# A change to a kernel

A Trainium2 kernel in raw Bass. Each change is traced through the code before it is run; then its result is given, and at the end why.

## The inputs

The reference program's inputs, by name, type and shape:

~~~text
x: float32 [12500, 64]
src: int32 [400000]
dst: int32 [400000]
edge_type_64: int32 [400000]
edge_weight1: float32 [400000, 1]
L0_gnn_W1: float32 [128, 64]
L0_gnn_b1: float32 [64]
L0_gnn_W2: float32 [64, 64]
L0_gnn_b2: float32 [64]
L0_gnn_Wg: float32 [64, 64]
L0_gnn_bg: float32 [64]
L1_gnn_W_attn: float32 [64, 128]
L1_gnn_b_attn: float32 [64]
L1_gnn_w_out: float32 [64]
L2_gnn_W1: float32 [64, 64]
L2_gnn_as1: float32 [64]
L2_gnn_ad1: float32 [64]
L2_gnn_b1: float32 [64]
L2_gnn_bn_gamma: float32 [64]
L2_gnn_bn_beta: float32 [64]
L2_gnn_bn_mean: float32 [64]
L2_gnn_bn_var: float32 [64]
L2_gnn_W2: float32 [64, 64]
L2_gnn_as2: float32 [64]
L2_gnn_ad2: float32 [64]
L2_gnn_b2: float32 [64]
L3_gnn_basis: float32 [64, 64, 64]
L3_gnn_comp: float32 [64, 64]
L3_gnn_bias: float32 [64]
L3_gnn_res_w: float32 [64, 64]
L3_gnn_res_b: float32 [64]
L3_gnn_gamma: float32 [64]
L3_gnn_beta: float32 [64]
~~~

## The kernel

This version passes the check below. Parts that the changes do not touch are left out, as marked.

~~~python
from contextlib import ExitStack, contextmanager
# ... lines 2 to 7 stand in the diff
AX = mybir.AxisListType.X
P = 128
N = 12500
E = 400000
D = 64
R = 64
K = -(-N // P)
NP = P * K
L = E // P
T = 25
CH = L // T
RING = 3
# ... lines 20 to 23 left out
NSMP = L // T
# ... lines 25 to 32 left out
HALF = PART // 2
# ... lines 34 to 37 left out
def chunk_loop(eng, body):
    for j in range(HEAD):
        body(j, j % RING, j // RING)
    with eng.Fori(0, OUTER) as i:
        for v in range(RING):
            j = HEAD + v
            body(i * RING + j, j % RING, i + j // RING)
def since(j, first):
    return not isinstance(j, int) or j >= first
class Steps:
    def __init__(self, eng, sem):
        self.eng, self.sem, self.base, self.j, self.per, self.k = eng, sem, 0, None, 0, 0
    def chunk(self, j, per):
        if self.j is None:
            self.base += self.k
        self.j, self.per, self.k = j, per, 0
    def end_chunk(self):
        assert self.k == self.per, (self.k, self.per)
    def end_loop(self, chunks):
        self.base, self.j, self.k = self.base + chunks * self.per, None, 0
    def __call__(self, ins):
        self.k += 1
        ins.then_inc(self.sem, 1)
        value = self.base + self.k if self.j is None else self.j * self.per + (self.base + self.k)
        self.eng.wait_ge(self.sem, value)
def hold(eng, sem, value):
    eng.wait_ge(sem, value)
    eng.nop(nofuse=True)
def bc(ap, axis, shape):
    return ap.unsqueeze(axis).to_broadcast(shape)
def program(nc, x, src, dst, ety, ew, W, out):
    dram = lambda name, shape, dt=F32: nc.dram_tensor(name, shape, dt, kind="Internal").ap()
# ... lines 70 to 72 left out
    idx3_d = dram("idx3_d", [P, L], I32)
# ... lines 74 to 76 left out
    firstad_d = dram("firstad_d", [E, 1])
# ... lines 78 to 81 left out
    wr_d = dram("wr_d", [R, D * D])
    y_d = dram("y_d", [NP * R, D])
# ... lines 84 to 89 left out
    with ctx:
        ctx.enter_context(nc.allow_non_contiguous_dma(reason="columns of one element per partition"))
        def sb(c, name, shape, dt=F32):
            return c.enter_context(nc.sbuf_tensor(name, shape, dt))
# ... lines 94 to 103 left out
        def sem(name):
            scopes[-1].append(nc.alloc_semaphore(name))
            return scopes[-1][-1]
        def pool_dma_sem(name):
            return ctx.enter_context(nc.semaphore(name))
        bank = [ctx.enter_context(nc.psum_tensor(f"bank{i}", [P, 512], F32)) for i in range(8)]
        x_sb = sb(ctx, "x_sb", [P, K, D])
        ident = sb(ctx, "ident", [P, P])
# ... lines 112 to 114 left out
        cont = sb(ctx, "cont", [P, L])
# ... lines 116 to 125 left out
        with phase() as c:
            dst_i = sb(c, "dst_i", [P, L], I32)
            dstf = sb(c, "dstf", [P, L])
            prev0_i = sb(c, "prev0_i", [P, 1], I32)
            prev0 = sb(c, "prev0", [P, 1])
            src_i = sb(c, "src_i", [P, L], I32)
            ety_i = sb(c, "ety_i", [P, L], I32)
            zeros = sb(c, "zeros", [P, 6435])
# ... lines 134 to 146 left out
            lastq = sb(c, "lastq", [P, 1])
            valid = sb(c, "valid", [P, 1])
            trash_i = sb(c, "trash_i", [P, 1], I32)
            s_x0, s_x, s_dst, s_src, s_zero, s_iota, s_mask = (sem(n) for n in (
# ... lines 151 to 159 stand in the diff
            def _(sp):
                sp.dma_start(dst_i[:, :], dst_c).then_inc(s_dst, 16)
                sp.wait_ge(s_iota, 1)
                sp.dma_start(prev0_i[1:P, :], dst_c[0:P - 1, L - 1:L]).then_inc(s_dst, 16)
# ... lines 164 to 167 left out
                sp.wait_ge(s_i3, 1)
                sp.dma_start(idx3_d[:, :], src_i[:, :]).then_inc(s_i3d, 16)
                sp.wait_ge(s_st, 1)
                sp.dma_start(start_d.rearrange("(p k) f -> p (k f)", k=K), start[:, :]).then_inc(s_std, 16)
                sp.wait_ge(s_std, 16)
                sp.dma_start(end[0:P - 1, K - 1:K], start_d.rearrange("(p k) f -> p (k f)", k=K)[1:P, 0:1])\
                    .then_inc(s_en, 16)
                sp.wait_ge(s_la, 1)
                sp.dma_start(nodes(last_d), last_i[:, :]).then_inc(s_lad, 16)
                sp.wait_ge(s_i3d, 16)
            @block.scalar
            def _(act):
                xv = x_sb[:, :, :].rearrange("p k f -> p (k f)")
# ... lines 181 to 184 left out
                act.dma_start(xv[126:127, :], rows(126, 127)).then_inc(s_x, 16)
                rest = N - 127 * K
                act.dma_start(xv[127:128, 0:rest * D],
                              x[127 * K:N, :].rearrange("(p k) f -> p (k f)", k=rest)).then_inc(s_x, 16)
# ... lines 189 to 198 stand in the diff
                step = Steps(pool, s_mask)
                pool.iota(nid_i[:, :], [[1, K]], base=0, channel_multiplier=K)
                pool.iota(hi_i[:, :], [[0, 1]], base=L, channel_multiplier=L)
                pool.iota(trash_i[:, :], [[0, 1]], base=NP, channel_multiplier=1)
                pool.memset(prev0_i[:, :], -1).then_inc(s_iota, 1)
                step(pool.memset(ident[:, :], 0.0))
# ... lines 205 to 207 left out
                step(pool.affine_select(out=ident[:, :], in_=ident[:, :], compare_op=ALU.not_equal, fill=1.0,
# ... lines 209 to 214 left out
                for a in range(ACCS):
                    pool.dma_start(acc_d[a].rearrange("(p q) f -> p (q f)", p=P), zeros[:, :])\
                        .then_inc(acc_landed[a], 16)
                pool.wait_ge(s_smpd, 16)
                pool.wait_ge(s_b1, 1)
                for k in range(K):
                    pool.indirect_dma_start(
                        out=big[:, k * NSMP:(k + 1) * NSMP], out_offset=None, in_=smp_d,
                        in_offset=bass.IndirectOffsetOnAxis(ap=blk_i[:, k:k + 1], axis=0)).then_inc(s_g1, 16)
                pool.wait_ge(s_b2, 1)
                runs = dst.rearrange("(a b) -> a b", b=T)
                bigi = big[:, :].bitcast(I32)
                for k in range(K):
                    pool.indirect_dma_start(
                        out=bigi[:, k * T:(k + 1) * T], out_offset=None, in_=runs,
                        in_offset=bass.IndirectOffsetOnAxis(ap=blk_i[:, k:k + 1], axis=0)).then_inc(s_g2, 16)
                pool.wait_ge(s_lad, 16)
                pool.indirect_dma_start(
                    out=lastq_i[:, :], out_offset=None, in_=last_d,
                    in_offset=bass.IndirectOffsetOnAxis(ap=dst_i[:, 0:1], axis=0)).then_inc(s_lq, 16)
# ... lines 235 to 237 left out
            def _(pe):
                pe.wait_ge(s_cast, 1)
                pe.wait_ge(s_mask, 7)
                pe.matmul(bank[0][:, 0:P], lhsT=dstf[:, 0:1].to_broadcast([P, P]), rhs=ident[:, :],
                          start=True, stop=True)
                pe.matmul(bank[1][:, 0:P], lhsT=dstf[:, L - 1:L].to_broadcast([P, P]), rhs=ident[:, :],
                          start=True, stop=True).then_inc(s_row, 1)
            @block.vector
            def _(dve):
                step = Steps(dve, sem("order_setup"))
                dve.memset(x_sb[:, :, :], 0.0).then_inc(s_x0, 1)
                dve.memset(zeros[:, :], 0.0).then_inc(s_zero, 1)
                dve.wait_ge(s_dst, 32)
                step(dve.tensor_copy(dstf[:, :], dst_i[:, :]))
                step(dve.tensor_copy(smp[:, :], dstf[:, 0:L:T]))
# ... lines 253 to 256 left out
                step(dve.tensor_tensor(cont[:, 1:L], dstf[:, 1:L], dstf[:, 0:L - 1], ALU.is_equal))
# ... lines 258 to 267 left out
                step(dve.tensor_scalar(blk[:, :], cnt[:, :], 1.0, 0.0, ALU.subtract, ALU.max))
                dve.tensor_copy(blk_i[:, :], blk[:, :]).then_inc(s_b1, 1)
# ... lines 270 to 273 left out
                step(dve.tensor_scalar(cnt[:, :], cnt[:, :], 1.0, 0.0, ALU.subtract, ALU.max))
                step(dve.scalar_tensor_tensor(blk[:, :], blk[:, :], float(NSMP), cnt[:, :], ALU.mult, ALU.add))
                dve.tensor_copy(blk_i[:, :], blk[:, :]).then_inc(s_b2, 1)
# ... lines 277 to 279 left out
                dve.scalar_tensor_tensor(src_i[:, :], src_i[:, :], float(R), ety_i[:, :], ALU.mult, ALU.add)\
                    .then_inc(s_i3, 1)
# ... lines 282 to 289 left out
                dve.tensor_copy(end[:, 0:K - 1], start[:, 1:K]).then_inc(s_st, 1)
                dve.wait_ge(s_en, 16)
                dve.wait_ge(s_st, 1)
                step(dve.tensor_tensor(nonempty[:, :], end[:, :], start[:, :], ALU.is_gt))
                step(dve.tensor_scalar(end[:, :], end[:, :], 1.0, 0.0, ALU.subtract, ALU.max))
                dve.tensor_copy(last_i[:, :], end[:, :]).then_inc(s_la, 1)
# ... lines 296 to 304 left out
        def projection(tag, c, h_in, w, bias, cols, tab, off):
            xT = [sb(c, f"{tag}_xT{b}", [D, 2, HALF // 2 * P]) for b in range(2)]
            s_t, s_cp, s_mm, s_o = (sem(f"{tag}_{n}") for n in ("turned", "turn_copied", "multiplied", "put"))
            per_bank = 512 // cols
            def turn(pe, g):
# ... lines 310 to 312 left out
                for u in range((k1 - k0) // 2):
                    last = pe.transpose(bank[g % 2][:, u * P:(u + 1) * P],
                                        h_in[:, k0 + 2 * u:k0 + 2 * u + 2, :].rearrange("p k f -> p (k f)"),
                                        ident[:, :])
                last.then_inc(s_t, 1)
            def copy(act, g):
                k0, k1 = HALVES[g]
                n = (k1 - k0) // 2 * P
                act.wait_ge(s_t, g + 1)
                if g >= 2:
                    act.wait_ge(s_mm, g - 1)
                act.activation(xT[g % 2][:, 0, 0:n], bank[g % 2][0:D, 0:n], ACT.Copy)
                act.activation(xT[g % 2][:, 1, 0:n], bank[g % 2][D:2 * D, 0:n], ACT.Copy).then_inc(s_cp, 1)
            def multiply(pe, g):
# ... lines 327 to 330 left out
                for k in range(k1 - k0):
                    o = bank[2 + 2 * (g % 2) + k // per_bank]
                    last = pe.matmul(o[:, k % per_bank * cols:(k % per_bank + 1) * cols],
                                     lhsT=xT[g % 2][:, k % 2, k // 2 * P:(k // 2 + 1) * P], rhs=w,
                                     start=True, stop=True)
                last.then_inc(s_mm, 1)
            def put(dve, step, g):
                k0, k1 = HALVES[g]
                dve.wait_ge(s_mm, g + 1)
                for n, k in enumerate(range(k0, k1, per_bank)):
# ... lines 341 to 344 left out
        def halves(q):
            return [g for g, (k, _) in enumerate(HALVES) if PARTS[q][0] <= k < PARTS[q][1]]
        def node_block(tag, collect=None, load=None, update=None, act_update=None, norm=False, proj=None):
            with phase() as c:
# ... lines 349 to 351 left out
                s_x, s_cen, s_sq, s_var, s_std, s_tab = (sem(f"{tag}_{n}") for n in (
# ... lines 353 to 358 left out
                def _(pool):
                    if collect is not None:
                        for q, (k0, k1) in enumerate(PARTS):
                            for k in range(k0, k1):
                                pool.indirect_dma_start(
                                    out=collect[:, k, :], out_offset=None, in_=state_d,
                                    in_offset=bass.IndirectOffsetOnAxis(ap=last_i[:, k:k + 1], axis=0))\
                                    .then_inc(s_all[q], 16)
                    if proj:
                        target, source = proj["scatter"]
                        for g, (k0, k1) in enumerate(HALVES):
                            pool.wait_ge(s_o, g + 1)
                            for k in range(k0, k1):
                                pool.indirect_dma_start(
                                    out=target, out_offset=bass.IndirectOffsetOnAxis(ap=first_i[:, k:k + 1], axis=0),
# ... lines 374 to 377 left out
                        pool.indirect_dma_start(
                            out=head[:, :], out_offset=None, in_=head_table,
                            in_offset=bass.IndirectOffsetOnAxis(ap=head_i[:, 0:1], axis=0)).then_inc(s_sc, 16)
# ... lines 381 to 402 left out
                def _(pe):
                    if proj:
                        for q in range(len(PARTS)):
                            pe.wait_ge(s_x, q + 1)
                            for g in halves(q):
                                turn(pe, g)
                            for g in halves(q):
                                multiply(pe, g)
                @block.scalar
                def _(act):
                    for q, (k0, k1) in enumerate(PARTS):
                        if act_update:
                            act_update(act, q, k0, k1)
                        if norm:
                            act.wait_ge(s_cen, q + 1)
                            act.activation(sq[:, 0:k1 - k0, :], x_sb[:, k0:k1, :], ACT.Square).then_inc(s_sq, 1)
                            act.wait_ge(s_var, q + 1)
                            act.activation(m[:, k0:k1], m[:, k0:k1], ACT.Sqrt).then_inc(s_std, 1)
                        if proj:
                            for g in halves(q):
                                copy(act, g)
                @block.vector
                def _(dve):
                    step = Steps(dve, sem(f"order_{tag}"))
# ... lines 427 to 433 left out
                    for q, (k0, k1) in enumerate(PARTS):
                        xq, mq = x_sb[:, k0:k1, :], m[:, k0:k1]
# ... lines 436 to 440 left out
                        if norm:
                            step(dve.tensor_reduce(mq, xq, AX, ALU.add))
                            step(dve.tensor_scalar(mq, mq, 1.0 / D, None, ALU.mult))
                            dve.tensor_tensor(xq, xq, bc(mq, 2, wide), ALU.subtract).then_inc(s_cen, 1)
# ... lines 445 to 449 left out
                            dve.wait_ge(s_std, q + 1)
# ... lines 451 to 456 left out
        def layernorm(dve, act, step, sq, m, s_var, s_std, part):
            if part == "act":
                act.wait_ge(s_var, 1)
                act.activation(m[:, :], m[:, :], ACT.Sqrt).then_inc(s_std, 1)
                return
            step(dve.tensor_reduce(m[:, :], x_sb[:, :, :], AX, ALU.add))
            step(dve.tensor_scalar(m[:, :], m[:, :], 1.0 / D, None, ALU.mult))
            step(dve.tensor_tensor(x_sb[:, :, :], x_sb[:, :, :], bc(m[:, :], 2, [P, K, D]), ALU.subtract))
            step(dve.tensor_tensor(sq, x_sb[:, :, :], x_sb[:, :, :], ALU.mult))
            step(dve.tensor_reduce(m[:, :], sq, AX, ALU.add))
            dve.tensor_scalar(m[:, :], m[:, :], 1.0 / D, LN_EPS, ALU.mult, ALU.add).then_inc(s_var, 1)
            dve.wait_ge(s_std, 1)
            step(dve.reciprocal(m[:, :], m[:, :]))
            step(dve.tensor_tensor(x_sb[:, :, :], x_sb[:, :, :], bc(m[:, :], 2, [P, K, D]), ALU.mult))
# ... lines 471 to 475 left out
        with phase() as c:
# ... lines 477 to 480 left out
            s_w, s_bz, s_t, s_tc, s_g = (sem(f"l0w_{n}") for n in ("loaded", "cleared", "turned", "copied", "product"))
            block = c.enter_context(nc.Block())
            @block.sync
            def _(sp):
                sp.dma_start(w_pair[:, 0:D], W["L0_gnn_W1"][0:D, :]).then_inc(s_w, 16)
                sp.dma_start(w_pair[:, D:2 * D], W["L0_gnn_W1"][D:2 * D, :]).then_inc(s_w, 16)
                sp.dma_start(w_ig[:, 0:D], W["L0_gnn_W2"]).then_inc(s_w, 16)
                sp.dma_start(wg[:, :], W["L0_gnn_Wg"]).then_inc(s_w, 16)
                sp.dma_start(b2c[:, :], W["L0_gnn_b2"].unsqueeze(1)).then_inc(s_w, 16)
                sp.dma_start(b2r[:, 0:D], W["L0_gnn_b2"].unsqueeze(0)).then_inc(s_w, 16)
                sp.dma_start(b2r[:, D:2 * D], W["L0_gnn_bg"].unsqueeze(0)).then_inc(s_w, 16)
                sp.dma_start(bias_pair[:, D:2 * D], bc(W["L0_gnn_b1"], 0, [P, D])).then_inc(s_w, 16)
            @block.tensor
            def _(pe):
                pe.wait_ge(s_w, 128)
                pe.transpose(bank[0][0:D, 0:D], w_ig[:, 0:D], ident[0:D, 0:D]).then_inc(s_t, 1)
                pe.matmul(bank[1][0:1, 0:D], lhsT=b2c[:, :], rhs=wg[:, :], start=True, stop=True).then_inc(s_t, 1)
                pe.wait_ge(s_tc, 1)
                pe.matmul(bank[2][0:D, 0:D], lhsT=w2T[:, :], rhs=wg[:, :], start=True, stop=True).then_inc(s_g, 1)
            @block.vector
            def _(dve):
                step = Steps(dve, sem("order_l0w"))
                step(dve.memset(bias_pair[:, 0:D], 0.0))
                dve.wait_ge(s_w, 128)
                dve.wait_ge(s_t, 2)
                dve.tensor_copy(w2T[:, :], bank[0][0:D, 0:D]).then_inc(s_tc, 1)
                step(dve.tensor_tensor(b2r[:, D:2 * D], b2r[:, D:2 * D], bank[1][0:1, 0:D], ALU.add))
                for g in range(GRP):
                    dve.tensor_copy(bias_ig[:, g, :], b2r[:, :])
                dve.wait_ge(s_g, 1)
                step(dve.tensor_copy(w_ig[:, D:2 * D], bank[2][0:D, 0:D]))
        head0 = sb(w0, "head0", [P, D])
        with phase() as c:
            tab = sb(c, "tab0", [P, K, 2 * D])
            node_block("pair", proj={
                "of": (x_sb, w_pair[:, 0:2 * D], bias_pair[:, :], 2 * D, tab, 0),
                "stores": [(tabB_d, D, 2 * D), (tabA_d, 0, D)],
                "scatter": (firstrows_d, lambda k: tab[:, k, D:2 * D]), "head": (head0, tabB_d)})
        with phase() as c:
# ... lines 520 to 534 left out
            earlier = sb(c, "earlier", [P, GRP, P])
# ... lines 536 to 548 left out
            def _(sp):
                def body(j, r, n):
                    sp.wait_ge(s_to, j + 1)
                    sp.dma_start(idx[r][:, :], src_c[:, bass.ds(j * T, T)]).then_inc(s_idx[r], 16)
                    sp.wait_ge(s_brf, j + 1)
                    sp.dma_start(Br[r][:, :, :].rearrange("p t f -> p (t f)"),
                                 first_v[:, bass.ds(j * (T * D), T * D)]).then_inc(s_br[r], 16)
                chunk_loop(sp, body)
            @block.gpsimd
            def _(pool):
                def gather(j, r, n, t):
                    pool.indirect_dma_start(
                        out=G[r][:, t, :], out_offset=None, in_=tabA_d,
                        in_offset=bass.IndirectOffsetOnAxis(ap=idx[r][:, t:t + 1], axis=0)).then_inc(s_g[r], 16)
# ... lines 563 to 587 left out
            def _(act):
# ... lines 589 to 595 left out
                def body(j, r, n):
                    act.wait_ge(s_br[r], n * 16 + 16)
                    hold(act, s_F, j + 1)
                    act.activation(BT[:, :, :].rearrange("p f t -> p t f"), Br[r][:, :, :], ACT.Copy).then_inc(s_brf, 1)
                    act.activation(keep[:, :, 1:T],
                                   bc(cont[:, bass.ds(j * T + 1, T - 1)], 1, [P, D, T - 1]), ACT.Copy).then_inc(s_bt, 1)
                    relu(j, 0)
                    for g, (t0, m) in enumerate(GROUPS):
# ... lines 604 to 613 left out
                        act.activation(sums[r][:, t0:t0 + m, :], psC, ACT.Copy).then_inc(s_Co, 1)
# ... lines 615 to 649 left out
            def _(dve):
                step = Steps(dve, sem("order_e0"))
# ... lines 652 to 703 left out
                def _(sp):
                    xv = x_sb[:, :, :].rearrange("p k f -> p (k f)")
                    rows = lambda a, b: out[a * K:b * K, :].rearrange("(p k) f -> p (k f)", k=K)
                    for a, b in ((0, 96), (96, 126), (126, 127)):
                        sp.dma_start(rows(a, b), xv[a:b, :]).then_inc(s_out, 16)
                    rest = N - 127 * K
                    sp.dma_start(out[127 * K:N, :].rearrange("(p k) f -> p (k f)", k=rest),
                                 xv[127:128, 0:rest * D]).then_inc(s_out, 16)
                    sp.wait_ge(s_out, 64)
        def segments(tag, kind, table, idx_src, head, wrow, fin):
            width = {"attn": ROW + D, "gat": ROW, "rel": D}[kind]
            chans = D if kind == "rel" else D + 1
            with phase() as c:
# ... lines 717 to 740 left out
                s_st = [sem(f"{tag}_rows_stored{r}") for r in range(RING)]
# ... lines 742 to 752 left out
                def _(sp):
                    if kind == "gat":
                        sp.dma_start(adst[:, :], firstad_d.rearrange("(p l) f -> p (l f)", p=P)).then_inc(s_ad, 16)
                    def body(j, r, n):
                        if since(j, RING):
                            sp.wait_ge(s_used, j - (RING - 1))
                        sp.dma_start(idx[r][:, :], idx_src[:, bass.ds(j * T, T)]).then_inc(s_idx[r], 16)
                        if kind == "rel":
                            sp.dma_start(norm[r][:, :], norm_v[:, bass.ds(j * T, T)]).then_inc(s_br[r], 16)
                        if kind == "attn":
                            if since(j, RING):
                                sp.wait_ge(s_turn, j - (RING - 1))
                            sp.dma_start(Br[r][:, :, :].rearrange("p t f -> p (t f)"),
                                         first_v[:, bass.ds(j * (T * D), T * D)]).then_inc(s_br[r], 16)
                    chunk_loop(sp, body)
                @block.gpsimd
                def _(pool):
                    def body(j, r, n):
                        hold(pool, s_idx[r], n * 16 + 16)
                        if since(j, RING):
                            hold(pool, s_used, j - (RING - 1))
                        for t in range(T):
                            pool.indirect_dma_start(
                                out=G[r][:, t, :], out_offset=None, in_=table,
                                in_offset=bass.IndirectOffsetOnAxis(ap=idx[r][:, t:t + 1], axis=0))\
                                .then_inc(s_g[r], 16)
                    chunk_loop(pool, body)
                @block.scalar
                def _(act):
                    act.wait_ge(s_ini, 1)
                    def body(j, r, n):
                        if kind == "attn":
# ... lines 785 to 787 left out
                            act.activation(BT[:, :, :].rearrange("p f t -> p t f"), Br[r][:, :, :], ACT.Copy)
                            act.activation(keep[:, :, 1:T],
                                           bc(cont[:, bass.ds(j * T + 1, T - 1)], 1, [P, D, T - 1]),
                                           ACT.Copy).then_inc(s_turn, 1)
# ... lines 792 to 797 left out
                        act.activation(decay[:, :, 1:T],
                                       bc(wd[:, 0, 1:T], 1, [P, chans, T - 1]), ACT.Copy).then_inc(s_dc, 1)
                        if since(j, RING):
                            act.wait_ge(s_st[r], n * 16)
                        act.wait_ge(s_O, j + 1)
                        act.activation(rows[r][:, :, 0:chans].rearrange("p t f -> p f t"), O[:, :, :], ACT.Copy)\
                            .then_inc(s_rows, 1)
                        if kind != "rel":
                            act.activation(rows[r][:, :, D + 1], top[:, 1:T + 1], ACT.Copy).then_inc(s_rows, 1)
                        act.wait_ge(s_rows, (j + 1) * (1 if kind == "rel" else 2))
                        act.dma_start(state_v[:, bass.ds(j * (T * ROW), T * ROW)],
                                      rows[r][:, :, :].rearrange("p t f -> p (t f)")).then_inc(s_st[r], 16)
                    chunk_loop(act, body)
                    for r in range(RING):
                        act.wait_ge(s_st[r], 16 * len(range(r, CH, RING)))
                @block.vector
                def _(dve):
                    step = Steps(dve, sem(f"order_{tag}"))
# ... lines 816 to 830 left out
                    def body(j, r, n):
                        step.chunk(j, {"attn": 11, "gat": 10, "rel": 3}[kind])
                        step(dve.tensor_scalar(contc[:, :], cont[:, bass.ds(j * T, T)], 1.0, None, ALU.mult))
# ... lines 834 to 847 left out
                        if kind == "gat":
                            step(dve.tensor_tensor(logit[:, :], adst[:, bass.ds(j * T, T)], G[r][:, :, D + 1],
# ... lines 850 to 856 left out
                        else:
                            if since(j, 1):
                                dve.wait_ge(s_rows, j * 2)
                            step(dve.tensor_scalar(reset[:, :], contc[:, :], 1.0, BIG, ALU.subtract, ALU.mult))
# ... lines 861 to 864 left out
                            step(dve.tensor_tensor(arg[:, 0, :], arg[:, 0, :], top[:, 1:T + 1], ALU.subtract))
                            dve.tensor_tensor(arg[:, 1, :], logit[:, :], top[:, 1:T + 1], ALU.subtract)\
# ... lines 867 to 889 left out
        def hand_on(tag, fin):
            with phase() as c:
# ... lines 892 to 897 left out
                s_row, s_d, s_ex, s_m, s_t, s_c, s_in, s_ab, s_eab, s_new = (
# ... lines 899 to 904 left out
                def _(pe):
                    pe.matmul(bank[0][:, 0:P], lhsT=fin[:, D + 1:ROW].to_broadcast([P, P]), rhs=ident[:, :],
                              start=True, stop=True).then_inc(s_row, 1)
                    pe.wait_ge(s_m, 1)
                    pe.transpose(bank[1][:, 0:P], ex[:, :], ident[:, :]).then_inc(s_t, 1)
                    pe.wait_ge(s_c, 1)
                    pe.matmul(bank[2][:, 0:D + 1], lhsT=exT[:, :], rhs=fin[:, 0:D + 1],
                              start=True, stop=True).then_inc(s_in, 1)
                @block.scalar
                def _(act):
                    act.wait_ge(s_d, 1)
                    act.activation(ex[:, :], t1[:, :], ACT.Exp).then_inc(s_ex, 1)
                    act.wait_ge(s_ab, 1)
                    act.activation(ab[:, :], ab[:, :], ACT.Exp).then_inc(s_eab, 1)
                @block.gpsimd
                def _(pool):
                    pool.indirect_dma_start(out=U[:, :], out_offset=None, in_=state_d,
                                            in_offset=bass.IndirectOffsetOnAxis(ap=lastq_i[:, 0:1], axis=0))\
                        .then_inc(s_u, 16)
                    pool.wait_ge(s_new, 1)
                    pool.indirect_dma_start(out=state_d,
                                            out_offset=bass.IndirectOffsetOnAxis(ap=fix_i[:, 0:1], axis=0),
                                            in_=U[:, :], in_offset=None,
                                            bounds_check=E - 1, oob_is_err=False).then_inc(s_fix, 16)
                    pool.wait_ge(s_fix, 16)
                @block.vector
                def _(dve):
                    step = Steps(dve, sem(f"order_{tag}"))
                    step(dve.tensor_scalar(t1[:, :], carryT[:, :], 1.0, BIG, ALU.subtract, ALU.mult))
# ... lines 934 to 936 left out
                    dve.tensor_scalar(t1[:, :], t1[:, :], tops[:, 0:1], None, ALU.subtract).then_inc(s_d, 1)
                    dve.wait_ge(s_ex, 1)
                    dve.tensor_tensor(ex[:, :], ex[:, :], carryT[:, :], ALU.mult).then_inc(s_m, 1)
                    dve.wait_ge(s_t, 1)
# ... lines 941 to 943 left out
                    step(dve.tensor_tensor(ab[:, 0:1], tops[:, 0:1], tops[:, 1:2], ALU.subtract))
                    dve.tensor_tensor(ab[:, 1:2], U[:, D + 1:ROW], tops[:, 1:2], ALU.subtract).then_inc(s_ab, 1)
# ... lines 946 to 951 left out
        with phase() as w:
# ... lines 953 to 958 left out
            with phase() as c:
                s_w, s_t = sem("l1w_loaded"), sem("l1w_turned")
                block = c.enter_context(nc.Block())
                @block.sync
                def _(sp):
                    sp.dma_start(w_raw[:, :], W["L1_gnn_W_attn"]).then_inc(s_w, 16)
                    sp.dma_start(bias1[:, D:2 * D], bc(W["L1_gnn_b_attn"], 0, [P, D])).then_inc(s_w, 16)
                    sp.dma_start(wout[:, :], bc(W["L1_gnn_w_out"], 0, [P, D])).then_inc(s_w, 16)
                @block.tensor
                def _(pe):
                    pe.wait_ge(s_w, 48)
                    pe.transpose(bank[0][0:D, 0:D], w_raw[:, 0:D], ident[0:D, 0:D])
                    pe.transpose(bank[0][0:D, D:2 * D], w_raw[:, D:2 * D], ident[0:D, 0:D]).then_inc(s_t, 1)
                @block.vector
                def _(dve):
                    dve.memset(bias1[:, 0:D], 0.0)
                    dve.wait_ge(s_t, 1)
                    dve.tensor_copy(w_attn[:, :], bank[0][0:D, 0:2 * D])
            with phase() as c:
# ... lines 978 to 987 left out
                def update(dve, step, q, k0, k1):
# ... lines 989 to 996 left out
                    step(dve.tensor_tensor(x_sb[:, k0:k1, :], x_sb[:, k0:k1, :], B[:, 0, 0:n, 0:D], ALU.add))
                def extra(dve, step, k0, k1):
                    step(dve.memset(tab[:, k0:k1, D:ROW], 1.0))
                    step(dve.tensor_copy(tab[:, k0:k1, 0:D], x_sb[:, k0:k1, :]))
                node_block("n0", load=load, update=update, norm=True, proj={
                    "of": (x_sb, w_attn[:, :], bias1[:, :], 2 * D, tab, ROW), "extra": extra,
# ... lines 1003 to 1006 left out
        with phase() as w:
# ... lines 1008 to 1016 left out
            with phase() as c:
# ... lines 1018 to 1021 left out
                def _(sp):
                    for i in range(2):
                        sp.dma_start(w2c[i][:, :], W[f"L2_gnn_W{i + 1}"]).then_inc(s_w, 16)
                    for n, t in rowsw.items():
                        sp.dma_start(t[:, :], bc(W[f"L2_gnn_{n}"], 0, [P, D])).then_inc(s_w, 16)
                @block.scalar
                def _(act):
                    act.wait_ge(s_v, 1)
                    act.activation(rowsw["bn_var"][:, :], rowsw["bn_var"][:, :], ACT.Sqrt).then_inc(s_s, 1)
                @block.vector
                def _(dve):
                    step = Steps(dve, sem("order_l2w"))
                    g, be, mu, va = (rowsw[f"bn_{n}"][:, :] for n in ("gamma", "beta", "mean", "var"))
                    dve.memset(zero_row[:, :], 0.0)
                    dve.wait_ge(s_w, 16 * 12)
                    dve.tensor_scalar(va, va, BN_EPS, None, ALU.add).then_inc(s_v, 1)
                    dve.wait_ge(s_s, 1)
                    step(dve.reciprocal(va, va))
                    step(dve.tensor_tensor(g, g, va, ALU.mult))
                    step(dve.tensor_tensor(mu, mu, g, ALU.mult))
                    step(dve.tensor_tensor(be, be, mu, ALU.subtract))
            def conv_tables(conv, h_in):
# ... lines 1044 to 1051 left out
                return {"of": (h_in, w2c[conv - 1][:, :], zero_row[:, :], D, tab, 0), "extra": extra,
                        "stores": [(tabS_d, None, ad), (tabH_d, 0, ROW)],
                        "scatter": (firstad_d, lambda k: ad[:, k:k + 1]), "head": (heads[conv - 1], tabS_d)}
            with phase() as c:
# ... lines 1056 to 1058 left out
                def update(dve, step, q, k0, k1):
# ... lines 1060 to 1066 left out
                    step(dve.tensor_tensor(x_sb[:, k0:k1, :], x_sb[:, k0:k1, :], z[:, 0:n, :], ALU.add))
                node_block("n1", collect=S, update=update, norm=True, proj=conv_tables(1, x_sb))
            for conv in (1, 2):
# ... lines 1070 to 1073 left out
                with phase() as c:
# ... lines 1075 to 1085 left out
                    def update(dve, step, q, k0, k1):
# ... lines 1087 to 1092 left out
                        step(dve.tensor_scalar(mm, ne, 1.0, BIG, ALU.subtract, ALU.mult))
# ... lines 1094 to 1096 left out
                        step(dve.tensor_tensor(a, o, t, ALU.subtract))
                        dve.tensor_tensor(b, mm, t, ALU.subtract).then_inc(s_ab, 1)
# ... lines 1099 to 1113 left out
                            step(dve.tensor_tensor(hq, hq, bc(rowsw["bn_beta"][:, :], 1, wide), ALU.add))
                        else:
                            xq = x_sb[:, k0:k1, :]
                            step(dve.scalar_tensor_tensor(xq, zz, 0.0, xq, ALU.max, ALU.add))
# ... lines 1118 to 1124 stand in the diff
            NB = R * D // 512
            with phase() as c:
                comp = sb(c, "comp", [R, R])
                compT = sb(c, "compT", [R, R])
# ... lines 1129 to 1134 stand in the diff
                @block.sync
                def _(sp):
                    sp.dma_start(comp[:, :], W["L3_gnn_comp"]).then_inc(s_w, 16)
                    sp.dma_start(basis[:, :], W["L3_gnn_basis"].rearrange("b i o -> b (i o)")).then_inc(s_w, 16)
                    sp.dma_start(res_raw[:, :], W["L3_gnn_res_w"]).then_inc(s_w, 16)
                    for n, t in rows3.items():
                        sp.dma_start(t[:, :], bc(W[f"L3_gnn_{n}"], 0, [P, D])).then_inc(s_w, 16)
                    sp.wait_ge(s_w, 16 * 7)
# ... lines 1143 to 1151 stand in the diff
                    pe.transpose(bank[0][0:R, 0:R], comp[:, :], ident[0:R, 0:R])
                    pe.transpose(bank[0][0:D, D:2 * D], res_raw[:, :], ident[0:D, 0:D]).then_inc(s_t, 1)
                    pe.wait_ge(s_tc, 2)
                    for q in range(NB):
                        pe.matmul(bank[q][0:R, :], lhsT=compT[:, :], rhs=basis[:, q * 512:(q + 1) * 512],
                                  start=True, stop=True).then_inc(s_mm, 1)
                @block.vector
                def _(dve):
                    dve.wait_ge(s_t, 1)
                    dve.tensor_copy(compT[:, :], bank[0][0:R, 0:R]).then_inc(s_tc, 1)
                    dve.tensor_copy(w_res[:, :], bank[0][0:D, D:2 * D]).then_inc(s_tc, 1)
# ... lines 1163 to 1177 stand in the diff
                def trips(eng, body):
                    for t in range(3):
                        body(t, t % 2, t // 2)
                    with eng.Fori(0, (TRIPS - 5) // 2) as i:
                        body(i * 2 + 3, 1, i + 1)
                        body(i * 2 + 4, 0, i + 2)
                    for t in range(TRIPS - 2, TRIPS):
# ... lines 1185 to 1200 stand in the diff
                        for m in range(2 * NB):
                            h, q, e = m // NB, m % NB, m % 2
                            if m == 4 and not (isinstance(t, int) and t == TRIPS - 1):
# ... lines 1204 to 1212 stand in the diff
                    for m in range(e, 2 * NB, 2):
                        h, q = m // NB, m % NB
                        if q == e and since(t, 2):
                            hold(eng, s_y[2 * b + h], n * 16)
                        eng.wait_ge(s_mm[e], t * NB + (m // 2 + 1))
                        copy(yb[2 * b + h][:, q * 512:(q + 1) * 512], bank[1 + m % 4][:, :]).then_inc(s_ev[e], 1)
                        if m // 2 == 3 and not (isinstance(t, int) and t == TRIPS - 1):
                            turned(t + 1, 1 - b)
                @block.scalar
# ... lines 1222 to 1228 stand in the diff
                @block.vector
# ... lines 1230 to 1236 stand in the diff
                def _(sp):
                    def body(t, b, n):
                        for h in range(2):
                            for e in range(2):
                                sp.wait_ge(s_ev[e], t * NB + NB // 2 * (h + 1))
                            sp.dma_start(y_v[:, bass.ds(t * (2 * R * D) + h * R * D, R * D)], yb[2 * b + h][:, :])\
                                .then_inc(s_y[2 * b + h], 16)
                    trips(sp, body)
                    for b in range(4):
                        sp.wait_ge(s_y[b], 16 * len(range(b // 2, TRIPS, 2)))
            segments("e3", "rel", y_d, idx3_d, None, None, fin3)
            hand_on("f3", fin3)
            with phase() as c:
# ... lines 1250 to 1256 left out
                turn, copy, multiply, put, s_o = projection("l3p", c, x_sb, w_res[:, :], rows3["res_b"][:, :], D, res, 0)
                s_var, s_std, s_p, s_tot, s_bv, s_bs = (sem(f"n3_{n}") for n in (
# ... lines 1259 to 1261 left out
                def _(pool):
                    for k in range(K):
                        pool.indirect_dma_start(out=S[:, k, :], out_offset=None, in_=state_d,
                                                in_offset=bass.IndirectOffsetOnAxis(ap=last_i[:, k:k + 1], axis=0))\
                            .then_inc(s_all, 16)
                    pool.wait_ge(s_all, 16 * K)
                @block.tensor
                def _(pe):
                    turn(pe, 0)
                    for g in range(len(HALVES)):
                        if g + 1 < len(HALVES):
                            turn(pe, g + 1)
                        multiply(pe, g)
                    for v in range(2):
                        pe.wait_ge(s_p, v + 1)
                        pe.matmul(bank[v][:, 0:D], lhsT=ones[:, :], rhs=part[:, :], start=True, stop=True)\
                            .then_inc(s_tot, 1)
                @block.scalar
                def _(act):
                    for g in range(len(HALVES)):
                        copy(act, g)
                    act.wait_ge(s_bv, 1)
                    act.activation(mean[:, :], mean[:, :], ACT.Sqrt).then_inc(s_bs, 1)
                    layernorm(None, act, None, None, m, s_var, s_std, "act")
                @block.vector
                def _(dve):
                    step = Steps(dve, sem("order_n3"))
# ... lines 1289 to 1302 left out
                    step(dve.tensor_tensor(y, y, bc(mean[:, :], 1, [P, K, D]), ALU.subtract))
# ... lines 1304 to 1313 left out
                    step(dve.tensor_tensor(x_sb[:, :, :], x_sb[:, :, :], y, ALU.add))
                    layernorm(dve, None, step, y, m, s_var, s_std, "dve")
# ... lines 1316 to 1338 left out
~~~

## The check

Each version is built for the chip and then run in the instruction-level simulator with its race detector on. The run must end, and the outputs must be finite and agree with the reference within bounds. A version can fail by a data race, a semaphore race, a deadlock, NaN or inf, wrong values, a read of memory that it has not written, or a refusal by the build. The simulator fills memory that was never written with NaN and refuses most reads of bytes that still belong to an earlier tile.

## Change 1, to the kernel above

~~~diff
--- before.py
+++ after.py
@@ -2,6 +2,7 @@
 import concourse.bass as bass
 from concourse import mybir
 F32 = mybir.dt.float32
+BF16 = mybir.dt.bfloat16
 I32 = mybir.dt.int32
 ALU = mybir.AluOpType
 ACT = mybir.ActivationFunctionType
@@ -151,9 +152,10 @@
                 "x_cleared", "x_loaded", "dst_loaded", "src_loaded", "zeros_set", "iota_done", "mask_done"))
             s_cast, s_row, s_rowc, s_smp, s_smpd = (sem(n) for n in (
                 "dst_cast", "row_spread", "row_copied", "samples_cut", "samples_stored"))
-            s_b1, s_b2, s_st, s_std, s_en, s_la, s_lad, s_i3, s_i3d, s_fill = (sem(n) for n in (
+            s_b1, s_b2, s_st, s_std, s_en, s_la, s_lad, s_i3, s_i3d = (sem(n) for n in (
                 "block_found", "run_found", "start_found", "start_stored", "end_loaded", "last_found",
-                "last_stored", "idx3_made", "idx3_stored", "firstrows_cleared"))
+                "last_stored", "idx3_made", "idx3_stored"))
+            s_fill = [sem(f"firstrows_cleared{b}") for b in range(2)]
             s_g1, s_g2, s_lq = (pool_dma_sem(n) for n in ("samples_gathered", "runs_gathered", "lastq_gathered"))
             block = c.enter_context(nc.Block())
             @block.sync
@@ -189,10 +191,12 @@
                 act.wait_ge(s_zero, 1)
                 fr = firstrows_d.rearrange("(p l) f -> p (l f)", p=P)
                 for b in range(32):
-                    act.dma_start(fr[:, b * 6250:(b + 1) * 6250], zeros[:, 0:6250]).then_inc(s_fill, 16)
-                    act.wait_ge(s_fill, (b + 1) * 16)
-                act.dma_start(firstad_d.rearrange("(p l) f -> p (l f)", p=P), zeros[:, 0:L]).then_inc(s_fill, 16)
-                act.wait_ge(s_fill, 33 * 16)
+                    act.dma_start(fr[:, b * 6250:(b + 1) * 6250], zeros[:, 0:6250]).then_inc(s_fill[b % 2], 16)
+                    if b >= 1:
+                        act.wait_ge(s_fill[(b - 1) % 2], ((b - 1) // 2 + 1) * 16)
+                act.wait_ge(s_fill[1], 16 * 16)
+                act.dma_start(firstad_d.rearrange("(p l) f -> p (l f)", p=P), zeros[:, 0:L]).then_inc(s_fill[0], 16)
+                act.wait_ge(s_fill[0], 17 * 16)
                 act.wait_ge(s_x, 64)
             @block.gpsimd
             def _(pool):
@@ -1118,7 +1122,10 @@
                     node_block(f"{tg}n", collect=S, update=update, act_update=act_update, norm=(conv == 2),
                                proj=conv_tables(2, h_mid) if conv == 1 else None)
         with phase() as w:
-            w3 = sb(w, "w3", [D, R * D])
+            w_hh = sb(w, "w_hh", [P, R * D], BF16)
+            w_mm = sb(w, "w_mm", [P, R * D], BF16)
+            w_lh = sb(w, "w_lh", [P, R * D], BF16)
+            identb = sb(w, "identb", [P, P], BF16)
             w_res = sb(w, "w_res", [D, D])
             rows3 = {n: sb(w, f"row_{n}", [P, D]) for n in ("bias", "res_b", "gamma", "beta")}
             fin3 = sb(w, "fin3", [P, ROW])
@@ -1129,6 +1136,8 @@
                 basis = sb(c, "basis", [R, D * D])
                 wr = sb(c, "wr", [R, D * D])
                 res_raw = sb(c, "res_raw", [D, D])
+                w3 = sb(c, "w3", [P, R * D])
+                s_hi = sem("l3w_high_made")
                 s_w, s_t, s_tc, s_mm, s_wr, s_wrd, s_w3 = (sem(f"l3w_{n}") for n in (
                     "loaded", "turned", "copied", "mixed", "mix_copied", "mix_stored", "mix_loaded"))
                 block = c.enter_context(nc.Block())
@@ -1143,9 +1152,15 @@
                     sp.wait_ge(s_wr, NB)
                     sp.dma_start(wr_d, wr[:, :]).then_inc(s_wrd, 16)
                     sp.wait_ge(s_wrd, 16)
-                    sp.dma_start(w3[:, :].rearrange("i (r o) -> i r o", o=D),
+                    sp.dma_start(w3[0:D, :].rearrange("i (r o) -> i r o", o=D),
                                  wr_d.rearrange("r (i o) -> i r o", o=D)).then_inc(s_w3, 16)
-                    sp.wait_ge(s_w3, 16)
+                @block.scalar
+                def _(act):
+                    act.wait_ge(s_wrd, 16)
+                    act.dma_start(w3[D:P, :].rearrange("i (r o) -> i r o", o=D),
+                                  wr_d.rearrange("r (i o) -> i r o", o=D)).then_inc(s_w3, 16)
+                    act.wait_ge(s_hi, 1)
+                    act.activation(w_lh[D:P, :], w_hh[D:P, :], ACT.Copy)
                 @block.tensor
                 def _(pe):
                     pe.wait_ge(s_w, 16 * 7)
@@ -1163,15 +1178,24 @@
                     for q in range(NB):
                         dve.wait_ge(s_mm, q + 1)
                         dve.tensor_copy(wr[:, q * 512:(q + 1) * 512], bank[q][0:R, :]).then_inc(s_wr, 1)
+                    step = Steps(dve, s_hi)
+                    dve.tensor_copy(identb[:, :], ident[:, :])
+                    dve.wait_ge(s_w3, 32)
+                    step(dve.tensor_copy(w_hh[:, :], w3[:, :]))
+                    step(dve.tensor_tensor(w3[:, :], w3[:, :], w_hh[:, :], ALU.subtract))
+                    step(dve.tensor_copy(w_mm[:, :], w3[:, :]))
+                    step(dve.tensor_tensor(w3[0:D, :], w3[0:D, :], w_mm[0:D, :], ALU.subtract))
+                    step(dve.tensor_copy(w_lh[0:D, :], w3[0:D, :]))
             with phase() as c:
-                xc = sb(c, "l3_xc", [P, 2 * D])
-                xT = [sb(c, f"l3_xT{b}", [D, 2 * P]) for b in range(2)]
+                xc = sb(c, "l3_xc", [P, 2, 4, D], BF16)
+                left = sb(c, "l3_left", [P, 2, D])
+                xT = [sb(c, f"l3_xT{b}", [P, 4 * P], BF16) for b in range(2)]
+                turned_x = bank[0][:, 0:2 * P].bitcast(BF16)
                 yb = [sb(c, f"yb{b}", [P, R * D]) for b in range(4)]
                 s_cut, s_t, s_lo, s_hi = (sem(f"l3t_{n}") for n in ("cut", "turned", "low_copied", "high_copied"))
                 s_mm = [sem(f"l3t_multiplied{e}") for e in range(2)]
                 s_ev = [sem(f"l3t_copied{e}") for e in range(2)]
                 s_y = [sem(f"l3t_stored{b}") for b in range(4)]
-                xf = x_sb[:, :, :].rearrange("p k f -> p (k f)")
                 y_v = y_d.rearrange("(p q) f -> p (q f)", p=P)
                 TRIPS = K // 2
                 block = c.enter_context(nc.Block())
@@ -1185,16 +1209,28 @@
                         body(t, t % 2, t // 2)
                 @block.gpsimd
                 def _(pool):
+                    step = Steps(pool, sem("order_l3t"))
                     def body(t, b, n):
                         if since(t, 1):
                             hold(pool, s_t, t)
-                        pool.tensor_copy(xc[:, :], xf[:, bass.ds(t * (2 * D), 2 * D)]).then_inc(s_cut, 1)
+                        xt = x_sb[:, bass.ds(t * 2, 2), :]
+                        high, middle, high2, low = (xc[:, :, i, :] for i in range(4))
+                        step.chunk(t, 4)
+                        step(pool.tensor_copy(high, xt))
+                        step(pool.tensor_tensor(left[:, :, :], xt, high, ALU.subtract))
+                        pool.tensor_copy(high2, high)
+                        step(pool.tensor_copy(middle, left[:, :, :]))
+                        step(pool.tensor_tensor(left[:, :, :], left[:, :, :], middle, ALU.subtract))
+                        pool.tensor_copy(low, left[:, :, :]).then_inc(s_cut, 1)
                     trips(pool, body)
                 @block.tensor
                 def _(pe):
                     def turn(t):
                         hold(pe, s_cut, t + 1)
-                        pe.transpose(bank[0][:, 0:P], xc[:, :], ident[:, :]).then_inc(s_t, 1)
+                        for i in range(4):
+                            ins = pe.transpose(turned_x[:, i * P:(i + 1) * P],
+                                               xc[:, i // 2, 2 * (i % 2):2 * (i % 2) + 2, :], identb[:, :])
+                        ins.then_inc(s_t, 1)
                     def body(t, b, n):
                         hold(pe, s_lo, t + 1)
                         hold(pe, s_hi, t + 1)
@@ -1204,9 +1240,11 @@
                                 turn(t + 1)
                             if m >= 4 or since(t, 1):
                                 hold(pe, s_ev[e], t * NB + (m // 2 - 1))
-                            pe.matmul(bank[1 + m % 4][:, :],
-                                      lhsT=xT[b][:, h * P:(h + 1) * P],
-                                      rhs=w3[:, q * 512:(q + 1) * 512], start=True, stop=True).then_inc(s_mm[e], 1)
+                            for i, (xpart, wpart) in enumerate(((0, w_hh), (0, w_mm), (1, w_lh))):
+                                ins = pe.matmul(bank[1 + m % 4][:, :],
+                                                lhsT=xT[b][:, (2 * h + xpart) * P:(2 * h + xpart + 1) * P],
+                                                rhs=wpart[:, q * 512:(q + 1) * 512], start=(i == 0), stop=(i == 2))
+                            ins.then_inc(s_mm[e], 1)
                     turn(0)
                     trips(pe, body)
                 def copies(eng, e, t, b, n, turned, copy):
@@ -1222,7 +1260,7 @@
                 def _(act):
                     def turned(t, b):
                         act.wait_ge(s_t, t + 1)
-                        act.activation(xT[b][:, 0:P], bank[0][0:D, 0:P], ACT.Copy).then_inc(s_lo, 1)
+                        act.activation(xT[b][:, 0:2 * P], turned_x[:, 0:2 * P], ACT.Copy).then_inc(s_lo, 1)
                     turned(0, 0)
                     trips(act, lambda t, b, n: copies(act, 0, t, b, n, turned,
                                                    lambda o, a: act.activation(o, a, ACT.Copy)))
@@ -1230,7 +1268,7 @@
                 def _(dve):
                     def turned(t, b):
                         dve.wait_ge(s_t, t + 1)
-                        dve.tensor_copy(xT[b][:, P:2 * P], bank[0][D:2 * D, 0:P]).then_inc(s_hi, 1)
+                        dve.tensor_copy(xT[b][:, 2 * P:4 * P], turned_x[:, 2 * P:4 * P]).then_inc(s_hi, 1)
                     turned(0, 0)
                     trips(dve, lambda t, b, n: copies(dve, 1, t, b, n, turned, lambda o, a: dve.tensor_copy(o, a)))
                 @block.sync
~~~

### Trace

1. Hunks in order.
   - Adds `BF16`.
   - `s_fill` becomes two semaphores.
   - The 32 zero fills of `firstrows_d` alternate between them, two in flight; `firstad_d` follows.
   - `w3` leaves the outer phase; `w_hh`, `w_mm`, `w_lh` (bf16 [128, 4096]) and `identb` join it.
   - `w3` [128, 4096] fp32 and `s_hi` join the weight phase.
   - A second load fills `w3[D:P]` from the scalar queue; the sync queue's wait on `s_w3` goes; ScalarE writes `w_lh[D:P]`.
   - VectorE makes the three weight parts and `identb`.
   - `xc` becomes [128, 2, 4, 64] bf16; `left` is new; `xT` is [128, 512] bf16; `turned_x` is a bf16 view of bank 0; `xf` goes.
   - GpSimd splits x into three parts under `order_l3t`.
   - PE does four transposes per trip and three matmuls per output bank.
   - ScalarE and VectorE each copy half the columns of `turned_x`.

2. Fill loop. b=0 adds 16 to `s_fill[0]` with no wait. b=1 adds to `s_fill[1]`, then waits `s_fill[0]` ≥ 16. b=2 therefore reuses `s_fill[0]` only after fill 0 has landed. b=17 waits `s_fill[0]` ≥ (16//2+1)*16 = 144, nine fills (0, 2, ..., 16). b=31 waits `s_fill[0]` ≥ 256, then `s_fill[1]` ≥ 256 covers fill 31. The `firstad_d` store makes `s_fill[0]` 272 = 17*16. Each semaphore has one DMA in flight, which meets the Trainium skill's DMA warning about two transfers sharing one semaphore. Destinations are disjoint slices of 6250. Closed.

3. Can the weight load be read too early? Both DMAs add 16 to `s_w3`, and `dve.wait_ge(s_w3, 32)` is their total, so no partial mixture of the two meets it. Each queue first waits `s_wrd` ≥ 16, so `wr_d` is written. Rows 0:64 and 64:128 of `w3` are disjoint. The removed sync wait has VectorE's wait in its place, before the block ends.

4. Weight parts. `Steps(dve, s_hi)` gives values 1 to 5.
   - Step 1 writes all 128 rows of `w_hh`; step 2 leaves the residue in `w3`.
   - Step 3 writes all of `w_mm`; step 4 subtracts it on rows 0:64; step 5 writes `w_lh[0:D]`.
   - ScalarE waits `s_hi` ≥ 1, already the value at which `w_hh` is complete, and writes `w_lh[D:P]`. Nobody writes `w_hh` afterwards, and the `w_lh` halves are disjoint.
   
   The two-input subtractions start both operands at partition 0, so the different-quadrant case does not arise. `identb` comes from the old `ident`, which is fp32 zeros and ones and exact in bf16. The next phase reads all of these after the block. `s_hi` is rebound there to a different semaphore, but the earlier functions belong to the earlier block.

5. Space in the weight phase: `w3`, `basis` and `wr` are 16 KiB each per partition, and the bf16 parts 24 KiB. `x_sb` is 98*64*4 = 25,088 bytes and `cont` 12,500. In the next phase `yb` takes 64 KiB and the new buffers about 4 KiB. The printed sizes are far below the usable space.

6. GpSimd split. There are four `step` calls: high, first subtraction, middle, second subtraction; `step.chunk(t, 4)` agrees. Trip 0 waits for 1 to 4, trip 1 for 5 to 8, trip 3 (i=0) for 13 to 16, trip 48 for 193 to 196. TRIPS = 49: 3 peeled, 22*2 in the loop, 2 at the end. `base` stays 0, since only the first call finds `j` None, with `k` = 0.
   Is `high2` finished when `s_cut` rises? It is unstepped, but `middle` follows it in strict FIFO per Q7, and `low` raises `s_cut` after `middle` has completed on all cores. Its source `high` was waited for, and its partitions are the same. `left` is read by `low`; its next write comes after `hold(pool, s_t, t)`, which needs PE's transposes after that `s_cut`. `xc` is rewritten only after that same hold, and `s_t` rises on the last of four in-order transposes. Closed.

7. Transposes. `bank[0][:, 0:2 * P]` is 1024 bytes per partition, 512 bf16, and four outputs of 128 fill it. Input, identity and output are all bf16, as PSUM transposes require; the runs are even and 4-byte aligned, the case in which each element lands at its own address. A transpose clears bank bits but not data, so the earlier outputs survive. The input `xc[:, i // 2, 2 * (i % 2):2 * (i % 2) + 2, :]` has 2*64 contiguous elements, though it is passed as a 3-D view; whether the builder wants it flattened is not shown. The same holds for the bitcast of a slice to a narrower type.

8. Arithmetic. Block i = 2h + xpart holds [high; middle] for xpart 0 and [high; low] for xpart 1. `w_hh` = [w1; w1], `w_mm` = [w2; w2], `w_lh` = [w3; w1]. The sum is high·w1 + middle·w1 + high·w2 + middle·w2 + high·w3 + low·w1. The dropped terms are about 2^-24 relative, so values stay near fp32. Accumulation has `start` on i=0 and `stop` on i=2, in order, in fp32, one group open in a bank. `turn(t + 1)` at m=4 goes between groups, into bank 0 rather than banks 1 to 4.

9. PE waits. `hold(pe, s_lo, t + 1)` and `s_hi` precede trip t, so both readers of bank 0 are done before `turn(t + 1)` overwrites it. `xT[1-b]` is rewritten after `s_mm[e]` ≥ t*8+4, past all of trip t-1. With NB = 8, s_mm[e] gains 8 per trip, as its waits expect, because only the third matmul increments. No cycle appears: PE's m=6 needs `s_ev` from m=2, and the turned copy follows m=6 on ScalarE, m=7 on VectorE.

10. Bank 0 readers. ScalarE reads `turned_x[:, 0:2 * P]` and VectorE `turned_x[:, 2 * P:4 * P]`, each after `s_t` ≥ t+1, with no order between them. Before, they read partitions 0:64 and 64:128, different quadrants; now both read all four quadrants of one bank. The Trainium skill's PSUM page says two engines reading one bank × quadrant at once raise `PSUM_COLLISION` on silicon, reads included. So this is a real hardware hazard. As memory accesses they are read against read of disjoint bytes, and the values cannot depend on order in a model of memory contents. Whether the simulator's detector treats two reads of a bank as a conflict is not printed; that is the main open risk.

11. Weighing. Semaphore counts, arithmetic, coverage of new bytes and hand-overs close. What remains is the shared-bank read of step 10, which fails only if the detector models bank conflicts between reads, and the two view forms of step 7. A detector of data races orders writes against other accesses, and every write to bank 0 is ordered by `hold(pe, s_lo, t + 1)`, `hold(pe, s_hi, t + 1)` and the `s_t` waits. The forecast is a pass, with the unordered bank 0 reads as the riskiest new access; a failure would most likely be a bank conflict.

Verdict before the run: it passes the check (chance of passing: 62 in 100).

### Result

The version failed with a data race.

~~~text
PsumBankConflict: PSUM bank conflict (core 0): Activation READ(bank0) and the earlier DVE READ(bank0) both use PSUM bank 0, partitions 0-31, and nothing orders them: the earlier instruction is DVE instruction #10513 and engine Activation is only synchronized with DVE instructions through #10512.
Prior Instruction I-16215 : DVE TensorCopy wait:S[l3t_turned]>=1 out=[dt.bfloat16@l3_xT0_set+256:[[512, 128], [1, 256]]] in=[dt.bfloat16@bank0_set+256:[[1024, 128], [1, 256]]]  update:S[l3t_high_copied]++1
Current Instruction I-16006 : ACT Activation wait:S[l3t_turned]>=1 out=[dt.bfloat16@l3_xT0_set:[[512, 128], [1, 256]]] in=[dt.bfloat16@bank0_set:[[1024, 128], [1, 256]], 0, 1, 0] func=ActivationFunctionType.Copy  update:S[l3t_low_copied]++1
~~~

## Trying a fix

Step 10: the TensorCopy (#10513) and the Activation both wait only for `l3t_turned` ≥ 1 and read `bank0`, partitions 0-31. A repair must order these reads. One wait on `s_lo` in VectorE's `turned` suffices, because PE already holds the next `turn` for both copies.

~~~diff
--- before.py
+++ after.py
@@ -1269,4 +1269,5 @@
                     def turned(t, b):
                         dve.wait_ge(s_t, t + 1)
+                        dve.wait_ge(s_lo, t + 1)
                         dve.tensor_copy(xT[b][:, 2 * P:4 * P], turned_x[:, 2 * P:4 * P]).then_inc(s_hi, 1)
                     turned(0, 0)
~~~

VectorE's copy now follows ScalarE's, and ScalarE's next read follows `turn`, which PE holds for `s_hi`. The next `s_lo` increment is therefore ordered after the new wait. No cycle forms: ScalarE copies after m=6 and needs nothing of VectorE's m=7. Space and counts stay the same. The remaining risk is a fault hidden later in the run, such as an ordering in the GpSimd split or the accuracy of the parts; a pass is likely. Chance of passing: 85 in 100.

The patched version passed the check.

The pass confirms that a single wait in VectorE's `turned` cures the conflict and that no further fault showed in this check; the patched version was not run on a chip. It gives up the overlap of ScalarE's and VectorE's copies of `turned_x`. "A repair must order these reads" is too strong: placing the two halves of `turned_x` in different banks would also separate them.

## Why change 1 failed

Two engines may not access one PSUM bank × quadrant at once, whether they read or write, and disjoint columns do not separate them. The Trainium skill's PSUM page states this. The passing kernel's `bank[0][0:D, 0:P]` and `bank[0][D:2 * D, 0:P]` shared no quadrant.

By that page a chip is exposed too: overlapping reads raise `PSUM_COLLISION` and mostly return wrong data (not run here).

The trace in hindsight. Step 10 named the pair and the rule, then set the rule aside because the reads touch disjoint bytes. Step 11 made that the verdict: "A detector of data races orders writes against other accesses". The first run refutes this, since it reports two reads that nothing orders. Step 10 was right that the detector's treatment of such reads "is not printed", but the PSUM page counts reads against reads, and that should have weighed against the change. The waits cited in step 11, `hold(pe, s_lo, t + 1)` and `hold(pe, s_hi, t + 1)`, order PE's writes and never the two readers of one trip. `act.wait_ge(s_t, t + 1)` and `dve.wait_ge(s_t, t + 1)` release both together, which shows the conflict before the run. The view forms left open in step 7 are settled: the patched version keeps them and passes. The counts of steps 2, 6 and 9 hold on recount.

To carry over. When two of TensorE, ScalarE and VectorE access one PSUM bank, check that the accesses are ordered or fall in different quadrants of it. Disjoint columns do not protect them, even when both only read.
